# A change to a kernel

A Trainium2 kernel in raw Bass. Each change is traced through the code before it is run; then its result is given, and at the end why.

## The inputs

The reference program's inputs, by name, type and shape:

~~~text
x: float32 [4, 1024, 256]
ctx_768: float32 [4, 64, 192]
L0_xattn_Wq: float32 [256, 256]
L0_xattn_bq: float32 [256]
L0_xattn_Wk: float32 [192, 256]
L0_xattn_bk: float32 [256]
L0_xattn_Wv: float32 [192, 256]
L0_xattn_bv: float32 [256]
L0_ffn_Wg: float32 [8, 256]
L0_ffn_W1: float32 [8, 256, 1024]
L0_ffn_b1: float32 [8, 1024]
L0_ffn_W2: float32 [8, 1024, 256]
L0_ffn_b2: float32 [8, 256]
~~~

## The kernel

This version passes the check below. Parts that the changes do not touch are left out, as marked.

~~~python
from contextlib import ExitStack
import concourse.bass as bass
from concourse import mybir
P = 128
F32 = mybir.dt.float32
F32R = mybir.dt.float32r
BF16 = mybir.dt.bfloat16
I32 = mybir.dt.int32
ALU = mybir.AluOpType
ACT = mybir.ActivationFunctionType
AX = mybir.AxisListType
EPS = 1e-5
ROUNDER = 12582912.0
TOP_K = 2
CAP_RATIO = 1.05
def upto(value):
    return max(value, 0) if isinstance(value, int) else value
def xattn_moe(nc, x, ctx_in, Wq, bq, Wk, bk, Wv, bv, Wg, W1, b1, W2, b2, out):
    B, S, D = x.shape
    T = B * S
    KEYS, CD = ctx_in.shape[1:]
    E, _, H = W1.shape
    C = int(round(TOP_K * T * CAP_RATIO / E))
    TILES = T // P
    PAIRS = TILES // 2
    PB = PAIRS // B
    KD = D // P
    HC = H // P
    CR = CD - P
    ST = -(-C // P)
    UT = 3
    UE = ST // UT
    LAST = (C - (ST - 1) * P + 1) // 2 * 2
    SLOTS = ST * P
    UNITS = E * UE
    BODY = 2 * UE
    ROW = D + E
    NT = E * ST
    KG = KEYS + E
    CH = 8
    assert KD == 2 and PB == 4 and ST % UT == 0 and UE == 3 and KEYS == 64 and P < CD <= 2 * P and TILES % 2 == 0
    with ExitStack() as stack:
        def sb(name, shape, dt=F32):
            return stack.enter_context(nc.sbuf_tensor(name, shape, dt))
        def sem(name):
            return stack.enter_context(nc.semaphore(name))
        rows_dram = nc.dram_tensor("rows_scratch", (T + P, ROW), F32).ap()
        bank = [stack.enter_context(nc.psum_tensor(f"bank{i}", [P, 512], F32)) for i in range(8)]
        ps_xT, ps_score, ps_pT, ps_att = bank[0], bank[1], bank[2], bank[3:5]
        ps_prefix, ps_total, ps_table = bank[5], bank[6], bank[7]
# ... lines 51 to 66 left out
        def tmp(name, shape, dt=F32):
            return early.enter_context(nc.sbuf_tensor(name, shape, dt))
        iota_slot = tmp("iota_slot", [P, P, CH], BF16)
        iota_tile = tmp("iota_tile", [P, NT, CH], BF16)
        tile_no = tmp("tile_no", [P, TILES], BF16)
        iota_e8 = tmp("iota_e8", [P, TILES, E])
        row1 = tmp("row1", [P, 1])
        trash = tmp("trash", [P, NT])
        before = tmp("before", [P, P], BF16)
        ones_bf = tmp("ones_bf", [P, P], BF16)
        ones = tmp("ones", [P, P])
        zeros_bf = tmp("zeros_bf", [P, 4 * NT], BF16)
        mean_w = tmp("mean_w", [P, P])
        minus_half = tmp("minus_half", [P, 2])
        scan_keep = tmp("scan_keep", [P, TOP_K * E, TILES])
        wq_sb = tmp("wq_sb", [P, KD, D])
        wk_sb = tmp("wk_sb", [P, 2, D])
        wv_sb = tmp("wv_sb", [P, 2, ROW])
# ... lines 85 to 131 left out
        gates = tmp("gates", [P, TILES, E])
        best = tmp("best", [P, TOP_K, TILES])
        same = tmp("same", [P, TILES, E])
        choice = tmp("choice", [P, TOP_K, TILES])
        hot = tmp("hot", [P, TOP_K, TILES, E], BF16)
        rest = tmp("rest", [P, TILES, E])
        running = tmp("running", [P, TOP_K * E, TILES])
        place = tmp("place", [P, TOP_K * E, TILES])
        picked = tmp("picked", [P, TOP_K * E, TILES])
        count = tmp("count", [P, TOP_K, TILES])
        over = tmp("over", [P, TOP_K, TILES])
        slot = tmp("slot", [P, TOP_K, TILES])
        tile_f = tmp("tile_f", [P, TOP_K, TILES])
        slot_lo = tmp("slot_lo", [P, TOP_K, TILES], BF16)
        tile_of = tmp("tile_of", [P, TOP_K, TILES], BF16)
        slot_hot = tmp("slot_hot", [P, TOP_K, P, CH], BF16)
        tile_hot = tmp("tile_hot", [P, TOP_K, NT, CH], BF16)
        tokens_hot = tmp("tokens_hot", [P, TOP_K, 2, NT, CH], BF16)
# ... lines 150 to 165 left out
        prep_pe, prep_dve, prep_act = sem("prep_pe"), sem("prep_dve"), sem("prep_act")
        pool_waits, act_waits, dve_waits, pe_waits = sem("pool_waits"), sem("act_waits"), sem("dve_waits"), sem("pe_waits")
        x_in = [sem(f"x_in{i}") for i in range(4)]
        xT_made, xT_copied, scores_made, scores_read = sem("xT_made"), sem("xT_copied"), sem("scores_made"), sem("scores_read")
# ... lines 170 to 177 left out
        gmax_made, gsub_made, gexp_made, gsum_made, ginv_made, gates_made, rows_gated = (
            sem("gmax_made"), sem("gsub_made"), sem("gexp_made"), sem("gsum_made"), sem("ginv_made"),
            sem("gates_made"), sem("rows_gated"))
        route = sem("route")
        counts_made = sem("counts_made")
        tile_hot_made, hot_made, hot_free = sem("tile_hot_made"), sem("hot_made"), sem("hot_free")
        table_made, slots_ready = sem("table_made"), sem("slots_ready")
        w1_in, w2_in = sem("w1_in"), sem("w2_in")
        b2_in = [sem("b2_in0"), sem("b2_in1")]
# ... lines 187 to 197 left out
        def one(view, i):
            if isinstance(i, int):
                return view[i]
            names = "abc"[:len(view.shape) - 1]
            return view[bass.ds(i, 1)].rearrange(f"o {' '.join(names)} -> (o {names[0]}) {' '.join(names[1:])}")
        def cols(ap, start, size):
            return ap[:, start:start + size] if isinstance(start, int) else ap[:, bass.ds(start, size)]
        def steps_of_part1(eng, step):
            for s in range(PB):
                step(0, s, [s - lag >= 0 for lag in range(5)])
            with eng.Fori(1, PAIRS // PB) as it:
                for j in range(PB):
                    step(it, j, [True] * 5)
            for s in range(PAIRS, PAIRS + PB):
                step(PAIRS // PB, s - PAIRS, [s - lag < PAIRS for lag in range(5)])
        def gates_due(it, j):
            return j % 2 == 1 and not (isinstance(it, int) and it == 0)
        def gate_batch(it, j):
            return 2 * it + (j - 3) // 2
        def steps_of_part3(eng, step):
            with eng.Fori(0, UNITS // BODY - 1) as it:
                for u in range(BODY):
                    step(it, u, False)
            for u in range(BODY):
                step(UNITS // BODY - 1, u, True)
        def tile_rows(u, j):
            return LAST if u % UE == UE - 1 and j == UT - 1 else P
        def unit_cols(u):
            return (UT - 1) * P + tile_rows(u, UT - 1)
        block = stack.enter_context(nc.Block())
        @block.sync
        def _(sp):
            def load_x(pair, ring):
                sp.dma_start(x_sb[:, ring, :, 0:D], one(x_pairs, pair)).then_inc(x_in[ring], 16)
            sp.dma_start(ctx_sb[:], ctx_in.rearrange("b k c -> (b k) c").rearrange("(n p) c -> p n c", p=P)).then_inc(attn_in, 16)
            for w, t in ((Wk, wk_sb), (Wv, wv_sb)):
                sp.dma_start(t[:, 0, 0:D], w[0:P, :]).then_inc(attn_in, 16)
                sp.dma_start(t[0:CR, 1, 0:D], w[P:CD, :]).then_inc(attn_in, 16)
            sp.dma_start(wq_sb[:], Wq.rearrange("(k p) h -> p k h", p=P)).then_inc(attn_in, 16)
            with nc.allow_non_contiguous_dma(reason="two columns of 128 biases"):
                sp.dma_start(bq_sb[:], bq.rearrange("(k p) -> p k", p=P)).then_inc(attn_in, 16)
                sp.dma_start(bk_sb[:], bk.rearrange("(k p) -> p k", p=P)).then_inc(attn_in, 16)
                sp.dma_start(bv_col[:], bv.rearrange("(k p) -> p k", p=P)).then_inc(attn_in, 16)
            sp.dma_start(bv_sb[:, 0:D], bv.rearrange("(o d) -> o d", o=1).to_broadcast([P, D])).then_inc(attn_in, 16)
            sp.dma_start(wg_sb[:], Wg).then_inc(wg_in, 16)
            load_x(0, 0)
            sp.dma_start(b1_sb[:], b1.rearrange("e (c p) -> (e c) p", p=P)).then_inc(b1_in, 16)
            sp.wait_ge(zeroed, 1)
            quarter = P // 4
            for i, stored in enumerate(x1_stored + rows_stored):
                sp.dma_start(rows_dram[T + i * quarter:T + (i + 1) * quarter, :], zeros[0:quarter, :]).then_inc(stored, 16)
            def load_w1(e):
                sp.dma_start(w1_raw[:], one(w1_view, e)).then_inc(w1_in, 16)
            def load_w2(e):
                sp.dma_start(w2_raw[:], one(w2_view, e)).then_inc(w2_in, 16)
            def load_b2(e, ring):
                sp.dma_start(b2_wide[:, ring], (b2[e:e + 1] if isinstance(e, int) else b2[bass.ds(e, 1)]).to_broadcast([P, D])).then_inc(b2_in[ring], 16)
            def step1(it, j, on):
                pair = 4 * it + j
                if on[0] and not (isinstance(it, int) and pair == 0):
                    sp.wait_ge(x1_made, upto(pair - 3))
                    load_x(pair, j)
                if on[4]:
                    sp.wait_ge(x1_made, pair - 3)
                    sp.dma_start(one(out_pairs, pair - 4), x1[:, j % 2, :, 0:D]).then_inc(x1_stored[j % 2], 16)
            steps_of_part1(sp, step1)
            load_w1(0)
            load_w2(0)
            load_b2(0, 0)
            def step3(it, u, last):
                e = 2 * it + u // UE
                if last and u >= UE:
                    return
                if u % UE == 0:
                    sp.wait_ge(w1_hi_made, 4 * e + 4)
                    sp.wait_ge(w1_lo_made, 4 * e + 4)
                    load_w1(e + 1)
                    sp.wait_ge(w2_hi_made, 4 * e + 4)
                    sp.wait_ge(w2_lo_made, 4 * e + 4)
                    load_w2(e + 1)
                    sp.wait_ge(y_summed, UT * UE * e + 1)
                    load_b2(e + 1, (u // UE + 1) % 2)
            steps_of_part3(sp, step3)
            sp.wait_ge(y_added, 16 * (UT * UNITS + 1))
        @block.gpsimd
        def _(pool):
            n = 0
            def const(ins):
                nonlocal n
                n += 1
                ins.then_inc(consts, 1)
# ... lines 289 to 300 left out
            pool.wait_ge(zeroed, 3)
            const(pool.affine_select(out=before[:], in_=before[:], compare_op=ALU.is_ge, fill=0.0, base=0, pattern=[[-1, P]], channel_multiplier=1))
            pool.wait_ge(zeroed, 4)
            const(pool.affine_select(out=scan_keep[:], in_=scan_keep[:], compare_op=ALU.is_gt, fill=0.0, base=0, pattern=[[0, TOP_K * E], [1, TILES]], channel_multiplier=0))
            pool.wait_ge(consts, n)
            def step1(it, j, on):
                pair = 4 * it + j
                if on[3]:
                    r, ring = (j - 3) % 2, (j - 3) % 4
                    pool.wait_ge(mv2_made, pair - 2)
                    pool.sem_inc(pool_waits, 1)
                    pool.tensor_scalar(var2[:, r], mv2[:, r, :, 1], 1.0, EPS, ALU.mult, ALU.add)
                    pool.tensor_scalar(nmean2[:, r], mv2[:, r, :, 0], -1.0, 0.0, ALU.mult, ALU.add).then_inc(var2_made, 1)
                    pool.wait_ge(var2_made, pair - 2)
                    pool.tensor_tensor(rstd2[:, r], var2[:, r], minus_half[:], ALU.pow).then_inc(rstd2_made, 1)
                    pool.wait_ge(rstd2_made, pair - 2)
                    pool.tensor_tensor(shift2[:, r], nmean2[:, r], rstd2[:, r], ALU.mult).then_inc(shift2_made, 1)
                    pool.wait_ge(shift2_made, pair - 2)
                    pool.wait_ge(rows_stored[ring // 2], 16 * (it + (j - 3) // 4 + 1))
                    pool.sem_inc(pool_waits, 1)
                    for t in range(2):
                        ins = pool.tensor_scalar(rows[:, ring, t], x1[:, r, t], rstd2[:, r, t:t + 1], shift2[:, r, t:t + 1], ALU.mult, ALU.add)
                    ins.then_inc(rows_made, 1)
                if on[0]:
                    r = j % 2
                    pool.wait_ge(mv1_made, pair + 1)
                    pool.wait_ge(score_scaled, upto(pair - 1))
                    pool.sem_inc(pool_waits, 1)
                    pool.tensor_scalar(var1[:, r], mv1[:, r, :, 1], 1.0, EPS, ALU.mult, ALU.add).then_inc(var1_made, 1)
                    pool.wait_ge(var1_made, pair + 1)
                    pool.tensor_tensor(rstd1[:, r], var1[:, r], minus_half[:], ALU.pow).then_inc(rstd1_made, 1)
            steps_of_part1(pool, step1)
            def w1_low(e, par):
                w1h, w1l, raw = (a[:].rearrange("p k (b h) -> p (k b) h", b=2) for a in (w1_hi[par], w1_lo[par], w1_raw))
                for b in range(4):
                    pool.wait_ge(w1_hi_made, 4 * e + b + 1)
                    pool.tensor_tensor(w1l[:, b], raw[:, b], w1h[:, b].bitcast(F32), ALU.subtract).then_inc(w1_lo_made, 1)
            def w2_low(e, par):
                w2h, w2l, raw = (a[:].rearrange("p (b c) d -> p b (c d)", b=4) for a in (w2_hi[par], w2_lo[par], w2_raw))
                for b in range(4):
                    pool.wait_ge(w2_hi_made, 4 * e + b + 1)
                    pool.tensor_tensor(w2l[:, b], raw[:, b], w2h[:, b].bitcast(F32), ALU.subtract).then_inc(w2_lo_made, 1)
            pool.wait_ge(w1_in, 16)
            w1_low(0, 0)
            pool.wait_ge(w2_in, 16)
            w2_low(0, 0)
            def gather(it, u):
                ring, index = u % 3, u % BODY
                unit = BODY * it + u
                pool.tensor_copy(unit_token[:, index], cols(slot_token, UT * unit, UT)).then_inc(unit_token_made, 1)
                pool.wait_ge(unit_token_made, unit + 1)
                pool.sem_inc(pool_waits, 1)
                for j in range(UT):
                    n_rows = tile_rows(u, j)
                    pool.indirect_dma_start(
                        gathered[0:n_rows, ring, j, :], None, rows_dram[:, :],
                        bass.IndirectOffsetOnAxis(ap=unit_token[0:n_rows, index, j:j + 1], axis=0),
                    ).then_inc(rows_in[ring], 16)
            for ring in range(2):
                pool.wait_ge(rows_stored[ring], 16 * (PAIRS // 4 + 1))
            for ring in range(2):
                pool.wait_ge(x1_stored[ring], 16 * (PAIRS // 2 + 1))
            pool.wait_ge(slots_ready, 1)
            for u in range(3):
# ... lines 365 to 389 left out
        def _(act):
            act.wait_ge(prep_dve, 6)
            for n, part in ((0, P), (1, CR)):
                act.copy(ctxT_twice[0:part, n], ctxT[0:part, n, :].rearrange("p (b o k) -> p b o k", b=B, o=1).to_broadcast([part, B, 2, KEYS])).then_inc(prep_act, 1)
            def step1(it, j, on):
                pair = 4 * it + j
                if on[2]:
                    r = j % 2
                    act.wait_ge(pT_made, upto(pair - 1))
                    act.wait_ge(att_made, upto(pair - 3))
                    act.copy(pT[:, r], ps_pT[:, 0:P]).then_inc(pT_copied, 1)
                if on[0]:
                    r = j % 2
                    act.wait_ge(xT_made, pair + 1)
                    act.wait_ge(scores_made, upto(pair - 1))
                    act.copy(xT[:, r], ps_xT[:].rearrange("p (k t) -> p k t", k=KD)).then_inc(xT_copied, 1)
                if on[1]:
                    act.wait_ge(scores_read, pair)
                    act.copy(x_sb[:, (j - 1) % 4, :, D:ROW], ps_score[:, 0:2 * KG].rearrange("p (t c) -> p t c", t=2)[:, :, KEYS:KG]).then_inc(xg_copied, 1)
                if on[1]:
                    r = (j - 1) % 2
                    act.wait_ge(score_scaled, pair)
                    act.wait_ge(pT_made, upto(pair - 2))
                    act.wait_ge(pinv_made, upto(pair - 2))
                    for t in range(2):
                        ins = act.activation(prob[:, r, t], score[:, r, t], ACT.Exp, bias=nmax[:, r, t:t + 1], accum_out=psum_row[:, r, t:t + 1])
                    ins.then_inc(probs_made, 1)
                if gates_due(it, j):
                    act.wait_ge(gsub_made, gate_batch(it, j))
                    act.activation(gexp[:, j // 2], gsub[:, j // 2], ACT.Exp).then_inc(gexp_made, 1)
                if on[1] and j in (1, 2):
                    v_to, v_made = (v_first, v_first_made) if j == 1 else (v_rest, v_rest_made)
                    v_now = v_sb[:, it] if isinstance(it, int) else v_sb[:, bass.ds(it, 1)].rearrange("p o d -> p (o d)")
                    act.wait_ge(prep_dve, 27)
                    act.wait_ge(att_made, upto(pair - 2))
                    act.sem_inc(act_waits, 1)
                    act.copy(v_to[:], v_now).then_inc(v_made, 1)
                if gates_due(it, j):
                    act.wait_ge(rows_gated, gate_batch(it, j))
                    act.dma_start(one(rows_batches, gate_batch(it, j) - 1), rows[:, j - 1:j + 1].rearrange("p n t d -> p (n t) d")).then_inc(rows_stored[j // 2], 16)
            steps_of_part1(act, step1)
            def w1_high(e, par, b):
                w1h, raw = (a[:].rearrange("p k (b h) -> p (k b) h", b=2) for a in (w1_hi[par], w1_raw))
                act.copy(w1h[:, b], raw[:, b]).then_inc(w1_hi_made, 1)
            def w2_high(e, par, b):
                w2h, raw = (a[:].rearrange("p (b c) d -> p b (c d)", b=4) for a in (w2_hi[par], w2_raw))
                act.copy(w2h[:, b], raw[:, b]).then_inc(w2_hi_made, 1)
# ... lines 437 to 439 left out
            act.wait_ge(w2_in, 16)
            for b in range(4):
                w2_high(0, 0, b)
            def input_high(it, u):
                unit, N = BODY * it + u, unit_cols(u)
                for k in range(KD):
                    act.wait_ge(turned, unit + 1)
                    act.wait_ge(up_made, upto(HC * (unit - 1) + 1))
                    act.copy(in_hi[u % 2][:, k, 0:N], ps_turn[k][:, 0:N]).then_inc(in_hi_made, 1)
            def gelu(it, u, c):
                unit, N = BODY * it + u, unit_cols(u)
                e, chunk = 2 * it + u // UE, HC * u + c
                n = HC * unit + c
                act.wait_ge(up_made, n + 2)
                act.wait_ge(h_lo_made, upto(n - 2))
                act.sem_inc(act_waits, 1)
                act.activation(h_f32[:, chunk % 3, 0:N], ps_up[chunk % 3][:, 0:N], ACT.Gelu, bias=cols(b1T, HC * e + c, 1)).then_inc(gelu_made, 1)
            act.wait_ge(prep_dve, 16)
            input_high(0, 0)
# ... lines 459 to 480 left out
        def _(dve):
# ... lines 482 to 484 left out
            dve.memset(ones[:], 1.0).then_inc(zeroed, 1)
            dve.memset(before[:], -1.0).then_inc(zeroed, 1)
            dve.memset(scan_keep[:], 1.0).then_inc(zeroed, 1)
            dve.memset(ones_bf[:], 1.0).then_inc(zeroed, 1)
            dve.memset(mean_w[:], 1.0 / D).then_inc(zeroed, 1)
            dve.memset(zeros_bf[:], 0.0).then_inc(zeroed, 1)
            dve.memset(gathered[:], 0.0).then_inc(zeroed, 1)
            done = 0
            def prep(ins):
                nonlocal done
                done += 1
                ins.then_inc(prep_dve, 1)
# ... lines 497 to 534 left out
            def values():
                dve.wait_ge(prep_pe, 9)
                dve.wait_ge(prep_dve, 21)
                for b in range(B):
                    prep(dve.tensor_tensor(v_sb[:, b], bank[(5, 6, 7, 3)[b]][:, 0:ROW], bv_sb[:], ALU.add))
            def step1(it, j, on):
                pair = 4 * it + j
                if on[3]:
                    r, ring = (j - 3) % 2, (j - 3) % 4
# ... lines 544 to 561 left out
                if gates_due(it, j):
                    r, batch = j // 2, gate_batch(it, j)
                    logits = rows[:, j - 1:j + 1, :, D:ROW].rearrange("p n t e -> p (n t) e")
                    dve.wait_ge(rows_made, pair - 2)
                    dve.tensor_reduce(gmax[:, r], logits, AX.X, ALU.max).then_inc(gmax_made, 1)
                    dve.wait_ge(gmax_made, batch)
                    dve.tensor_tensor(gsub[:, r], logits, gmax[:, r].rearrange("p (t o) -> p t o", o=1).to_broadcast([P, 4, E]), ALU.subtract).then_inc(gsub_made, 1)
                if on[2]:
                    r = j % 2
                    dve.wait_ge(probs_made, upto(pair - 1))
                    dve.reciprocal(pinv[:, r], psum_row[:, r]).then_inc(pinv_made, 1)
                if on[1]:
# ... lines 574 to 581 left out
                    dve.wait_ge(scores_read, pair)
                    dve.tensor_reduce(nmax[:, r], score[:, r], AX.X, ALU.max, negate=True).then_inc(score_scaled, 1)
                if on[0]:
                    r, ring = j % 2, j % 4
# ... lines 586 to 595 left out
                if gates_due(it, j):
                    r, batch = j // 2, gate_batch(it, j)
                    dve.wait_ge(gexp_made, batch)
                    dve.tensor_reduce(gsum[:, r], gexp[:, r], AX.X, ALU.add).then_inc(gsum_made, 1)
                    dve.wait_ge(gsum_made, batch)
                    dve.reciprocal(ginv[:, r], gsum[:, r]).then_inc(ginv_made, 1)
# ... lines 602 to 604 left out
                    inv = ginv[:, r].rearrange("p (t o) -> p t o", o=1).to_broadcast([P, 4, E])
                    dve.tensor_tensor(rows[:, j - 1:j + 1, :, D:ROW].rearrange("p n t e -> p (n t) e"), gexp[:, r], inv, ALU.mult).then_inc(rows_gated, 1)
                    dve.tensor_tensor(to, gexp[:, r], inv, ALU.mult).then_inc(gates_made, 1)
                if isinstance(it, int) and it == 0 and j == 1:
                    values()
            steps_of_part1(dve, step1)
            n = 0
            def then(ins):
                nonlocal n
                n += 1
                ins.then_inc(route, 1)
                dve.wait_ge(route, n)
            def wide(ap):
                return ap.rearrange("p (t o) -> p t o", o=1).to_broadcast([P, TILES, E])
            dve.wait_ge(gates_made, PAIRS // 2)
            left = gates
            for k in range(TOP_K):
                then(dve.tensor_reduce(best[:, k], left[:], AX.X, ALU.max))
                then(dve.tensor_tensor(same[:], left[:], wide(best[:, k]), ALU.is_equal))
                then(dve.tensor_tensor(same[:], same[:], iota_e8[:], ALU.mult))
                then(dve.tensor_reduce(choice[:, k], same[:], AX.X, ALU.min))
                then(dve.tensor_tensor(hot[:, k], iota_e8[:], wide(choice[:, k]), ALU.is_equal))
                if k == 0:
                    then(dve.scalar_tensor_tensor(out=rest[:], in0=hot[:, 0], scalar=-2.0, in1=gates[:], op0=ALU.mult, op1=ALU.add))
                    left = rest
            hot_view = hot[:].rearrange("p k t e -> p k e t")
            dve.wait_ge(counts_made, 1)
            then(dve.tensor_tensor_scan(running[:].rearrange("p m t -> p (m t)"), scan_keep[:].rearrange("p m t -> p (m t)"), ps_total[:], 0.0, ALU.mult, ALU.add))
            then(dve.tensor_tensor(place[:].rearrange("p m t -> p (m t)"), running[:].rearrange("p m t -> p (m t)"), ps_prefix[:], ALU.add))
            for k in range(TOP_K):
                dve.tensor_tensor(picked[:, k * E:(k + 1) * E], place[:, k * E:(k + 1) * E], hot_view[:, k], ALU.mult)
            then(dve.tensor_copy(same[:], rest[:]))
            for k in range(TOP_K):
                ins = dve.tensor_reduce(count[:, k], picked[:, k * E:(k + 1) * E].rearrange("p e t -> p t e"), AX.X, ALU.add)
            then(ins)
            dve.tensor_scalar(over[:], count[:], float(C), 4.0 * NT, ALU.is_ge, ALU.mult)
            dve.scalar_tensor_tensor(out=slot[:, 0], in0=choice[:, 0], scalar=float(SLOTS), in1=count[:, 0], op0=ALU.mult, op1=ALU.add)
            then(dve.scalar_tensor_tensor(out=slot[:, 1], in0=choice[:, 1], scalar=float(SLOTS), in1=count[:, 1], op0=ALU.mult, op1=ALU.subtract))
            dve.tensor_scalar(slot[:, 0], slot[:, 0], float(SLOTS * E), None, ALU.add)
            then(dve.tensor_scalar(slot[:, 1], slot[:, 1], float(SLOTS * E + C - 1), None, ALU.add))
            then(dve.tensor_scalar(tile_f[:], slot[:], -(P - 1) / 2.0, 1.0 / P, ALU.add, ALU.mult))
            then(dve.tensor_scalar(tile_f[:], tile_f[:], ROUNDER, -ROUNDER, ALU.add, ALU.add))
            dve.scalar_tensor_tensor(out=slot_lo[:], in0=tile_f[:], scalar=-float(P), in1=slot[:], op0=ALU.mult, op1=ALU.add)
            then(dve.tensor_tensor(tile_of[:], tile_f[:], over[:], ALU.add))
            with dve.Fori(0, TILES // CH) as it:
                for k in range(TOP_K):
                    def of_chunk(row, size):
                        return cols(row, CH * it, CH).rearrange("p (o n) -> p o n", o=1).to_broadcast([P, size, CH])
                    dve.wait_ge(hot_free, 2 * it + k + 1)
                    dve.tensor_tensor(tile_hot[:, k], iota_tile[:], of_chunk(tile_of[:, k], NT), ALU.is_equal).then_inc(tile_hot_made, 1)
                    dve.tensor_tensor(slot_hot[:, k], iota_slot[:], of_chunk(slot_lo[:, k], P), ALU.is_equal)
                    dve.wait_ge(tile_hot_made, 2 * it + k + 1)
                    dve.tensor_scalar(tokens_hot[:, k, 0], tile_hot[:, k], row1[:], None, ALU.mult)
                    dve.tensor_tensor(tokens_hot[:, k, 1], tile_hot[:, k], of_chunk(tile_no, NT), ALU.mult).then_inc(hot_made, 1)
            dve.wait_ge(table_made, 1)
            then(dve.tensor_copy(table[:].rearrange("p k a c -> p (k a c)"), ps_table[:, 0:4 * NT]))
            then(dve.scalar_tensor_tensor(out=table0[:], in0=table[:, :, 1], scalar=float(P), in1=table[:, :, 0], op0=ALU.mult, op1=ALU.add))
            then(dve.scalar_tensor_tensor(out=table1[:], in0=table0[:, 0], scalar=0.0, in1=table0[:, 1], op0=ALU.is_equal, op1=ALU.mult))
            then(dve.tensor_tensor(table1[:], table1[:], table0[:, 0], ALU.add))
            then(dve.scalar_tensor_tensor(out=table2[:], in0=table1[:], scalar=0.0, in1=trash[:], op0=ALU.is_equal, op1=ALU.mult))
            dve.scalar_tensor_tensor(out=slot_token[:], in0=table1[:], scalar=-1.0, in1=table2[:], op0=ALU.add, op1=ALU.add).then_inc(slots_ready, 1)
            def input_low(it, u):
                unit, N, ring = BODY * it + u, unit_cols(u), u % 3
                e = 2 * it + u // UE
                for k in range(KD):
                    dve.wait_ge(in_hi_made, KD * unit + k + 1)
                    dve.tensor_tensor(in_lo[u % 2][:, k, 0:N], ps_turn[k][:, 0:N], in_hi[u % 2][:, k, 0:N].bitcast(F32), ALU.subtract).then_inc(in_lo_made, 1)
                gate = gathered[:, ring, :, D + e:D + e + 1] if isinstance(e, int) else gathered[:, ring, :, bass.ds(D + e, 1)]
                dve.wait_ge(y_ready, upto(UT * (unit - 2) + 1))
                dve.tensor_copy(gate_of[:, ring], gate.rearrange("p j o -> p (j o)")).then_inc(gate_copied, 1)
            def hidden_parts(it, u):
                unit, N = BODY * it + u, unit_cols(u)
                dve.wait_ge(down_made, upto(UT * (unit - 1) + 1))
                def low(c):
                    chunk = HC * u + c
                    dve.wait_ge(h_hi_made, HC * unit + c + 1)
                    dve.tensor_tensor(h_lo[u % 2][:, c, 0:N], h_f32[:, chunk % 3, 0:N], h_hi[u % 2][:, c, 0:N].bitcast(F32), ALU.subtract).then_inc(h_lo_made, 1)
                for c in range(HC):
                    chunk = HC * u + c
                    dve.wait_ge(gelu_made, HC * unit + c + 1)
                    dve.tensor_copy(h_hi[u % 2][:, c, 0:N], h_f32[:, chunk % 3, 0:N]).then_inc(h_hi_made, 1)
                    if c:
                        low(c - 1)
# ... lines 688 to 691 left out
            def step3(it, u, last):
# ... lines 693 to 700 left out
                for j in range(UT):
                    m, tile = tile_rows(u, j), UT * unit + j
                    dve.wait_ge(down_made, tile + 2)
                    dve.tensor_tensor(y_sum[0:m, j], ps_y[j][0:m, 0:D], b2_wide[0:m, par], ALU.add).then_inc(y_summed, 1)
                    dve.wait_ge(y_summed, tile + 2)
                    dve.tensor_scalar(y_out[0:m, j], y_sum[0:m, j], gate_of[0:m, u % 3, j:j + 1], None, ALU.mult).then_inc(y_ready, 1)
            steps_of_part3(dve, step3)
        @block.tensor
        def _(pe):
# ... lines 710 to 757 left out
            def values():
                pe.wait_ge(prep_dve, 23)
                pe.wait_ge(prep_act, 2)
                for b in range(B):
                    to = bank[(5, 6, 7, 3)[b]][:, 0:ROW]
                    pe.matmul(to, ctxT_twice[:, 0, b].rearrange("p o k -> p (o k)"), wv_sb[:, 0, :], start=True, stop=False)
                    ins = pe.matmul(to, ctxT_twice[0:CR, 1, b].rearrange("p o k -> p (o k)"), wv_sb[0:CR, 1, :], start=False, stop=True)
                ins.then_inc(prep_pe, 1)
            def step1(it, j, on):
                pair = 4 * it + j
                if on[1]:
                    r, start = (j - 1) % 2, KG * it + KG * ((j - 1) // 4)
                    pe.wait_ge(xT_copied, pair)
                    pe.wait_ge(scores_read, upto(pair - 1))
                    pe.wait_ge(xg_copied, upto(pair - 1))
                    for t in range(2):
                        for k in range(KD):
                            ins = pe.matmul(ps_score[:, t * KG:(t + 1) * KG], xT[:, r, k, t * P:(t + 1) * P],
                                            cols(a_sb[:, k].rearrange("p b c -> p (b c)"), start, KG), start=(k == 0), stop=(k == KD - 1))
                    ins.then_inc(scores_made, 1)
                if on[2]:
                    r = j % 2
                    pe.wait_ge(probs_made, upto(pair - 1))
                    pe.wait_ge(pT_copied, upto(pair - 2))
                    pe.sem_inc(pe_waits, 1)
                    pe.transpose(ps_pT[:, 0:P], prob[:, r].rearrange("p t k -> p (t k)"), ident[:]).then_inc(pT_made, 1)
                if on[0]:
                    pe.wait_ge(x_in[j % 4], 16 * (it + 1))
                    pe.wait_ge(xT_copied, pair)
                    for k in range(KD):
                        for t in range(2):
                            at = k * 2 * P + t * P
                            ins = pe.transpose(ps_xT[:, at:at + P], x_sb[:, j % 4, t, k * P:(k + 1) * P], ident[:])
                    ins.then_inc(xT_made, 1)
                    if isinstance(it, int) and it == 0 and j == 1:
                        values()
                if on[2]:
                    r = j % 2
                    v = v_first if j == 2 else v_rest
                    if j == 2:
                        pe.wait_ge(v_first_made, it + 1)
                    if j == 3:
                        pe.wait_ge(v_rest_made, it + 1)
                    pe.wait_ge(pT_copied, upto(pair - 1))
                    pe.wait_ge(x1_made, upto(pair - 2))
                    pe.sem_inc(pe_waits, 1)
                    for t in range(2):
                        half = slice(t * KEYS, (t + 1) * KEYS)
                        ins = pe.matmul(ps_att[t][:, 0:ROW], pT[half, r, :], v[half], start=True, stop=True)
                    ins.then_inc(att_made, 1)
            pe.wait_ge(prep_dve, 23)
            steps_of_part1(pe, step1)
            pe.wait_ge(route, 11)
            moving = hot[:].rearrange("p k t e -> p k e t")
            for k in range(TOP_K):
                half = slice(k * E * TILES, (k + 1) * E * TILES)
                pe.matmul(ps_total[:, half], ones_bf[:], moving[:, k], start=True, stop=True)
                ins = pe.matmul(ps_prefix[:, half], before[:], moving[:, k], start=True, stop=True)
            ins.then_inc(counts_made, 1)
            pe.matmul(ps_table[:, 0:4 * NT], zeros_bf[:, 0:P], zeros_bf[:], start=True, stop=False, skip_group_check=True)
            with pe.Fori(0, TILES // CH) as it:
                for k in range(TOP_K):
                    tokens = tokens_hot[:, k].rearrange("p a c n -> p n (a c)")
                    pe.wait_ge(hot_made, 2 * it + k + 1)
                    for n in range(CH):
                        ins = pe.matmul(ps_table[:, 2 * k * NT:2 * (k + 1) * NT], slot_hot[:, k, :, n], tokens[:, n], start=False, stop=False, skip_group_check=True)
                    ins.then_inc(hot_free, 1)
            pe.matmul(ps_table[:, 0:4 * NT], zeros_bf[:, 0:P], zeros_bf[:], start=False, stop=True, skip_group_check=True).then_inc(table_made, 1)
            def turn(it, u):
                unit, ring = BODY * it + u, u % 3
                pe.wait_ge(rows_in[ring], 16 * UT * (2 * it + u // 3 + 1))
                pe.wait_ge(in_lo_made, KD * unit)
                for k in range(KD):
                    for j in range(UT):
                        m = tile_rows(u, j)
                        ins = pe.transpose(ps_turn[k][:, j * P:j * P + m], gathered[0:m, ring, j, k * P:(k + 1) * P], ident[0:m, 0:m])
                ins.then_inc(turned, 1)
# ... lines 835 to 871 left out
            def step3(it, u, last):
                if not last or u + 1 < BODY:
                    up(it, u + 1)
                if not last or u + 2 < BODY:
                    turn(it, u + 2)
                down(it, u)
            steps_of_part3(pe, step3)
_INS = ["x", "ctx_768", "L0_xattn_Wq", "L0_xattn_bq", "L0_xattn_Wk", "L0_xattn_bk", "L0_xattn_Wv", "L0_xattn_bv",
        "L0_ffn_Wg", "L0_ffn_W1", "L0_ffn_b1", "L0_ffn_W2", "L0_ffn_b2"]
def kernel(**inputs):
# ... lines 882 to 887 left out
    for name in _INS:
        a = _np.ascontiguousarray(inputs[name])
        arrays[f"in_{name}_dram"] = a
        args.append(nc.dram_tensor(f"in_{name}_dram", a.shape, _mybir.dt.from_np(a.dtype), kind="ExternalInput").ap())
    B, S, D = inputs["x"].shape
    args.append(nc.dram_tensor("out_0_dram", (B * S + P, D), _mybir.dt.float32, kind="ExternalOutput").ap())
# ... lines 894 to 897 left out
~~~

## The check

Each version is built for the chip and then run in the instruction-level simulator with its race detector on. The run must end, and the outputs must be finite and agree with the reference within bounds. A version can fail by a data race, a semaphore race, a deadlock, NaN or inf, wrong values, a read of memory that it has not written, or a refusal by the build. The simulator fills memory that was never written with NaN and refuses most reads of bytes that still belong to an earlier tile.

## Change 1, to the kernel above

~~~diff
--- before.py
+++ after.py
@@ -38,6 +38,8 @@
     NT = E * ST
     KG = KEYS + E
     CH = 8
+    EARLY = TILES - CH
+    CHOICES = TOP_K * E
     assert KD == 2 and PB == 4 and ST % UT == 0 and UE == 3 and KEYS == 64 and P < CD <= 2 * P and TILES % 2 == 0
     with ExitStack() as stack:
         def sb(name, shape, dt=F32):
@@ -78,7 +80,7 @@
         zeros_bf = tmp("zeros_bf", [P, 4 * NT], BF16)
         mean_w = tmp("mean_w", [P, P])
         minus_half = tmp("minus_half", [P, 2])
-        scan_keep = tmp("scan_keep", [P, TOP_K * E, TILES])
+        scan_keep = tmp("scan_keep", [P, CHOICES * (TILES + 1)])
         wq_sb = tmp("wq_sb", [P, KD, D])
         wk_sb = tmp("wk_sb", [P, 2, D])
         wv_sb = tmp("wv_sb", [P, 2, ROW])
@@ -135,9 +137,10 @@
         choice = tmp("choice", [P, TOP_K, TILES])
         hot = tmp("hot", [P, TOP_K, TILES, E], BF16)
         rest = tmp("rest", [P, TILES, E])
-        running = tmp("running", [P, TOP_K * E, TILES])
-        place = tmp("place", [P, TOP_K * E, TILES])
-        picked = tmp("picked", [P, TOP_K * E, TILES])
+        running = tmp("running", [P, CHOICES * (TILES + 1)])
+        late_total = tmp("late_total", [P, CHOICES, CH + 1])
+        place = tmp("place", [P, CHOICES, TILES])
+        picked = tmp("picked", [P, CHOICES, TILES])
         count = tmp("count", [P, TOP_K, TILES])
         over = tmp("over", [P, TOP_K, TILES])
         slot = tmp("slot", [P, TOP_K, TILES])
@@ -180,6 +183,7 @@
             sem("gates_made"), sem("rows_gated"))
         route = sem("route")
         counts_made = sem("counts_made")
+        token_rows_made = sem("token_rows_made")
         tile_hot_made, hot_made, hot_free = sem("tile_hot_made"), sem("hot_made"), sem("hot_free")
         table_made, slots_ready = sem("table_made"), sem("slots_ready")
         w1_in, w2_in = sem("w1_in"), sem("w2_in")
@@ -220,10 +224,18 @@
                     step(it, u, False)
             for u in range(BODY):
                 step(UNITS // BODY - 1, u, True)
+        def scan_rows(buf):
+            at = CHOICES * EARLY
+            return ((buf[:, 0:at].rearrange("p (m t) -> p m t", m=CHOICES), EARLY),
+                    (buf[:, at:at + CHOICES * (CH + 1)].rearrange("p (m t) -> p m t", m=CHOICES), CH + 1))
+        def count_cols(ps, late):
+            at = CHOICES * EARLY
+            return ps[:, at:at + CHOICES * CH] if late else ps[:, 0:at]
         def tile_rows(u, j):
             return LAST if u % UE == UE - 1 and j == UT - 1 else P
         def unit_cols(u):
             return (UT - 1) * P + tile_rows(u, UT - 1)
+        routed = []
         block = stack.enter_context(nc.Block())
         @block.sync
         def _(sp):
@@ -301,7 +313,8 @@
             pool.wait_ge(zeroed, 3)
             const(pool.affine_select(out=before[:], in_=before[:], compare_op=ALU.is_ge, fill=0.0, base=0, pattern=[[-1, P]], channel_multiplier=1))
             pool.wait_ge(zeroed, 4)
-            const(pool.affine_select(out=scan_keep[:], in_=scan_keep[:], compare_op=ALU.is_gt, fill=0.0, base=0, pattern=[[0, TOP_K * E], [1, TILES]], channel_multiplier=0))
+            for keep, n_tiles in scan_rows(scan_keep):
+                const(pool.affine_select(out=keep, in_=keep, compare_op=ALU.is_gt, fill=0.0, base=0, pattern=[[0, CHOICES], [1, n_tiles]], channel_multiplier=0))
             pool.wait_ge(consts, n)
             def step1(it, j, on):
                 pair = 4 * it + j
@@ -391,6 +404,11 @@
             act.wait_ge(prep_dve, 6)
             for n, part in ((0, P), (1, CR)):
                 act.copy(ctxT_twice[0:part, n], ctxT[0:part, n, :].rearrange("p (b o k) -> p b o k", b=B, o=1).to_broadcast([part, B, 2, KEYS])).then_inc(prep_act, 1)
+            def token_rows(chunk):
+                for k in range(TOP_K):
+                    act.wait_ge(tile_hot_made, 2 * chunk + k + 1)
+                    act.wait_ge(hot_free, 2 * chunk + k + 1)
+                    act.activation(tokens_hot[:, k, 0], tile_hot[:, k], ACT.Copy, scale=row1[:]).then_inc(token_rows_made, 1)
             def step1(it, j, on):
                 pair = 4 * it + j
                 if on[2]:
@@ -424,6 +442,9 @@
                     act.wait_ge(att_made, upto(pair - 2))
                     act.sem_inc(act_waits, 1)
                     act.copy(v_to[:], v_now).then_inc(v_made, 1)
+                if isinstance(it, int) and it == PAIRS // PB and j == 2:
+                    with act.Fori(0, EARLY // CH - 1) as chunk:
+                        token_rows(chunk)
                 if gates_due(it, j):
                     act.wait_ge(rows_gated, gate_batch(it, j))
                     act.dma_start(one(rows_batches, gate_batch(it, j) - 1), rows[:, j - 1:j + 1].rearrange("p n t d -> p (n t) d")).then_inc(rows_stored[j // 2], 16)
@@ -440,6 +461,8 @@
             act.wait_ge(w2_in, 16)
             for b in range(4):
                 w2_high(0, 0, b)
+            token_rows(EARLY // CH - 1)
+            token_rows(EARLY // CH)
             def input_high(it, u):
                 unit, N = BODY * it + u, unit_cols(u)
                 for k in range(KD):
@@ -537,6 +560,60 @@
                 dve.wait_ge(prep_dve, 21)
                 for b in range(B):
                     prep(dve.tensor_tensor(v_sb[:, b], bank[(5, 6, 7, 3)[b]][:, 0:ROW], bv_sb[:], ALU.add))
+            n = 0
+            def then(ins):
+                nonlocal n
+                n += 1
+                ins.then_inc(route, 1)
+                dve.wait_ge(route, n)
+            def choose(k, t0, t1):
+                def wide(ap):
+                    return ap.rearrange("p (t o) -> p t o", o=1).to_broadcast([P, t1 - t0, E])
+                left = (gates, rest)[k][:, t0:t1]
+                some = same[:, t0:t1]
+                then(dve.tensor_reduce(best[:, k, t0:t1], left, AX.X, ALU.max))
+                then(dve.tensor_tensor(some, left, wide(best[:, k, t0:t1]), ALU.is_equal))
+                then(dve.tensor_tensor(some, some, iota_e8[:, t0:t1], ALU.mult))
+                then(dve.tensor_reduce(choice[:, k, t0:t1], some, AX.X, ALU.min))
+                then(dve.tensor_tensor(hot[:, k, t0:t1], iota_e8[:, t0:t1], wide(choice[:, k, t0:t1]), ALU.is_equal))
+                if k == 0:
+                    then(dve.scalar_tensor_tensor(out=rest[:, t0:t1], in0=hot[:, 0, t0:t1], scalar=-2.0, in1=gates[:, t0:t1], op0=ALU.mult, op1=ALU.add))
+            def slots(t0, t1):
+                late = t0 > 0
+                total, prefix = count_cols(ps_total, late), count_cols(ps_prefix, late)
+                (run, n_run), (keep, _) = scan_rows(running)[late], scan_rows(scan_keep)[late]
+                dve.wait_ge(counts_made, late + 1)
+                if late:
+                    dve.tensor_copy(late_total[:, :, 0], scan_rows(running)[0][0][:, :, EARLY - 1])
+                    then(dve.tensor_copy(late_total[:, :, 1:], total.rearrange("p (m t) -> p m t", m=CHOICES)))
+                    total = late_total[:].rearrange("p m t -> p (m t)")
+                then(dve.tensor_tensor_scan(run.rearrange("p m t -> p (m t)"), keep.rearrange("p m t -> p (m t)"), total, 0.0, ALU.mult, ALU.add))
+                then(dve.tensor_tensor(place[:, :, t0:t1], run[:, :, n_run - (t1 - t0):], prefix.rearrange("p (m t) -> p m t", m=CHOICES), ALU.add))
+                for k in range(TOP_K):
+                    ins = dve.tensor_tensor(picked[:, k * E:(k + 1) * E, t0:t1], place[:, k * E:(k + 1) * E, t0:t1], hot[:, k, t0:t1].rearrange("p t e -> p e t"), ALU.mult)
+                then(ins)
+                for k in range(TOP_K):
+                    ins = dve.tensor_reduce(count[:, k, t0:t1], picked[:, k * E:(k + 1) * E, t0:t1].rearrange("p e t -> p t e"), AX.X, ALU.add)
+                then(ins)
+                cut = slice(t0, t1)
+                dve.tensor_scalar(over[:, :, cut], count[:, :, cut], float(C), 4.0 * NT, ALU.is_ge, ALU.mult)
+                dve.scalar_tensor_tensor(out=slot[:, 0, cut], in0=choice[:, 0, cut], scalar=float(SLOTS), in1=count[:, 0, cut], op0=ALU.mult, op1=ALU.add)
+                then(dve.scalar_tensor_tensor(out=slot[:, 1, cut], in0=choice[:, 1, cut], scalar=float(SLOTS), in1=count[:, 1, cut], op0=ALU.mult, op1=ALU.subtract))
+                dve.tensor_scalar(slot[:, 0, cut], slot[:, 0, cut], float(SLOTS * E), None, ALU.add)
+                then(dve.tensor_scalar(slot[:, 1, cut], slot[:, 1, cut], float(SLOTS * E + C - 1), None, ALU.add))
+                then(dve.tensor_scalar(tile_f[:, :, cut], slot[:, :, cut], -(P - 1) / 2.0, 1.0 / P, ALU.add, ALU.mult))
+                then(dve.tensor_scalar(tile_f[:, :, cut], tile_f[:, :, cut], ROUNDER, -ROUNDER, ALU.add, ALU.add))
+                dve.scalar_tensor_tensor(out=slot_lo[:, :, cut], in0=tile_f[:, :, cut], scalar=-float(P), in1=slot[:, :, cut], op0=ALU.mult, op1=ALU.add)
+                then(dve.tensor_tensor(tile_of[:, :, cut], tile_f[:, :, cut], over[:, :, cut], ALU.add))
+            def one_hots(chunk):
+                for k in range(TOP_K):
+                    def of_chunk(row, size):
+                        return cols(row, CH * chunk, CH).rearrange("p (o n) -> p o n", o=1).to_broadcast([P, size, CH])
+                    dve.wait_ge(hot_free, 2 * chunk + k + 1)
+                    dve.tensor_tensor(tile_hot[:, k], iota_tile[:], of_chunk(tile_of[:, k], NT), ALU.is_equal).then_inc(tile_hot_made, 1)
+                    dve.tensor_tensor(slot_hot[:, k], iota_slot[:], of_chunk(slot_lo[:, k], P), ALU.is_equal)
+                    dve.wait_ge(tile_hot_made, 2 * chunk + k + 1)
+                    dve.tensor_tensor(tokens_hot[:, k, 1], tile_hot[:, k], of_chunk(tile_no, NT), ALU.mult).then_inc(hot_made, 1)
             def step1(it, j, on):
                 pair = 4 * it + j
                 if on[3]:
@@ -607,55 +684,23 @@
                     dve.tensor_tensor(to, gexp[:, r], inv, ALU.mult).then_inc(gates_made, 1)
                 if isinstance(it, int) and it == 0 and j == 1:
                     values()
+                if isinstance(it, int) and it == PAIRS // PB and j < 2:
+                    if j == 0:
+                        dve.wait_ge(gates_made, EARLY // 4)
+                    choose(j, 0, EARLY)
+                if isinstance(it, int) and it == PAIRS // PB and j == 2:
+                    routed.append(n)
+                    slots(0, EARLY)
+                    with dve.Fori(0, EARLY // CH - 1) as chunk:
+                        one_hots(chunk)
             steps_of_part1(dve, step1)
-            n = 0
-            def then(ins):
-                nonlocal n
-                n += 1
-                ins.then_inc(route, 1)
-                dve.wait_ge(route, n)
-            def wide(ap):
-                return ap.rearrange("p (t o) -> p t o", o=1).to_broadcast([P, TILES, E])
             dve.wait_ge(gates_made, PAIRS // 2)
-            left = gates
-            for k in range(TOP_K):
-                then(dve.tensor_reduce(best[:, k], left[:], AX.X, ALU.max))
-                then(dve.tensor_tensor(same[:], left[:], wide(best[:, k]), ALU.is_equal))
-                then(dve.tensor_tensor(same[:], same[:], iota_e8[:], ALU.mult))
-                then(dve.tensor_reduce(choice[:, k], same[:], AX.X, ALU.min))
-                then(dve.tensor_tensor(hot[:, k], iota_e8[:], wide(choice[:, k]), ALU.is_equal))
-                if k == 0:
-                    then(dve.scalar_tensor_tensor(out=rest[:], in0=hot[:, 0], scalar=-2.0, in1=gates[:], op0=ALU.mult, op1=ALU.add))
-                    left = rest
-            hot_view = hot[:].rearrange("p k t e -> p k e t")
-            dve.wait_ge(counts_made, 1)
-            then(dve.tensor_tensor_scan(running[:].rearrange("p m t -> p (m t)"), scan_keep[:].rearrange("p m t -> p (m t)"), ps_total[:], 0.0, ALU.mult, ALU.add))
-            then(dve.tensor_tensor(place[:].rearrange("p m t -> p (m t)"), running[:].rearrange("p m t -> p (m t)"), ps_prefix[:], ALU.add))
-            for k in range(TOP_K):
-                dve.tensor_tensor(picked[:, k * E:(k + 1) * E], place[:, k * E:(k + 1) * E], hot_view[:, k], ALU.mult)
-            then(dve.tensor_copy(same[:], rest[:]))
-            for k in range(TOP_K):
-                ins = dve.tensor_reduce(count[:, k], picked[:, k * E:(k + 1) * E].rearrange("p e t -> p t e"), AX.X, ALU.add)
-            then(ins)
-            dve.tensor_scalar(over[:], count[:], float(C), 4.0 * NT, ALU.is_ge, ALU.mult)
-            dve.scalar_tensor_tensor(out=slot[:, 0], in0=choice[:, 0], scalar=float(SLOTS), in1=count[:, 0], op0=ALU.mult, op1=ALU.add)
-            then(dve.scalar_tensor_tensor(out=slot[:, 1], in0=choice[:, 1], scalar=float(SLOTS), in1=count[:, 1], op0=ALU.mult, op1=ALU.subtract))
-            dve.tensor_scalar(slot[:, 0], slot[:, 0], float(SLOTS * E), None, ALU.add)
-            then(dve.tensor_scalar(slot[:, 1], slot[:, 1], float(SLOTS * E + C - 1), None, ALU.add))
-            then(dve.tensor_scalar(tile_f[:], slot[:], -(P - 1) / 2.0, 1.0 / P, ALU.add, ALU.mult))
-            then(dve.tensor_scalar(tile_f[:], tile_f[:], ROUNDER, -ROUNDER, ALU.add, ALU.add))
-            dve.scalar_tensor_tensor(out=slot_lo[:], in0=tile_f[:], scalar=-float(P), in1=slot[:], op0=ALU.mult, op1=ALU.add)
-            then(dve.tensor_tensor(tile_of[:], tile_f[:], over[:], ALU.add))
-            with dve.Fori(0, TILES // CH) as it:
-                for k in range(TOP_K):
-                    def of_chunk(row, size):
-                        return cols(row, CH * it, CH).rearrange("p (o n) -> p o n", o=1).to_broadcast([P, size, CH])
-                    dve.wait_ge(hot_free, 2 * it + k + 1)
-                    dve.tensor_tensor(tile_hot[:, k], iota_tile[:], of_chunk(tile_of[:, k], NT), ALU.is_equal).then_inc(tile_hot_made, 1)
-                    dve.tensor_tensor(slot_hot[:, k], iota_slot[:], of_chunk(slot_lo[:, k], P), ALU.is_equal)
-                    dve.wait_ge(tile_hot_made, 2 * it + k + 1)
-                    dve.tensor_scalar(tokens_hot[:, k, 0], tile_hot[:, k], row1[:], None, ALU.mult)
-                    dve.tensor_tensor(tokens_hot[:, k, 1], tile_hot[:, k], of_chunk(tile_no, NT), ALU.mult).then_inc(hot_made, 1)
+            choose(0, EARLY, TILES)
+            choose(1, EARLY, TILES)
+            routed.append(n)
+            one_hots(EARLY // CH - 1)
+            slots(EARLY, TILES)
+            one_hots(EARLY // CH)
             dve.wait_ge(table_made, 1)
             then(dve.tensor_copy(table[:].rearrange("p k a c -> p (k a c)"), ps_table[:, 0:4 * NT]))
             then(dve.scalar_tensor_tensor(out=table0[:], in0=table[:, :, 1], scalar=float(P), in1=table[:, :, 0], op0=ALU.mult, op1=ALU.add))
@@ -807,21 +852,30 @@
                     ins.then_inc(att_made, 1)
             pe.wait_ge(prep_dve, 23)
             steps_of_part1(pe, step1)
-            pe.wait_ge(route, 11)
-            moving = hot[:].rearrange("p k t e -> p k e t")
-            for k in range(TOP_K):
-                half = slice(k * E * TILES, (k + 1) * E * TILES)
-                pe.matmul(ps_total[:, half], ones_bf[:], moving[:, k], start=True, stop=True)
-                ins = pe.matmul(ps_prefix[:, half], before[:], moving[:, k], start=True, stop=True)
-            ins.then_inc(counts_made, 1)
-            pe.matmul(ps_table[:, 0:4 * NT], zeros_bf[:, 0:P], zeros_bf[:], start=True, stop=False, skip_group_check=True)
-            with pe.Fori(0, TILES // CH) as it:
+            def counts(t0, t1):
+                late = t0 > 0
+                pe.wait_ge(route, routed[late])
+                for k in range(TOP_K):
+                    half = slice(k * E * (t1 - t0), (k + 1) * E * (t1 - t0))
+                    moving = hot[:, k, t0:t1].rearrange("p t e -> p e t")
+                    pe.matmul(count_cols(ps_total, late)[:, half], ones_bf[:], moving, start=True, stop=True)
+                    ins = pe.matmul(count_cols(ps_prefix, late)[:, half], before[:], moving, start=True, stop=True)
+                ins.then_inc(counts_made, 1)
+            def add_to_table(chunk):
                 for k in range(TOP_K):
                     tokens = tokens_hot[:, k].rearrange("p a c n -> p n (a c)")
-                    pe.wait_ge(hot_made, 2 * it + k + 1)
+                    pe.wait_ge(hot_made, 2 * chunk + k + 1)
+                    pe.wait_ge(token_rows_made, 2 * chunk + k + 1)
                     for n in range(CH):
                         ins = pe.matmul(ps_table[:, 2 * k * NT:2 * (k + 1) * NT], slot_hot[:, k, :, n], tokens[:, n], start=False, stop=False, skip_group_check=True)
                     ins.then_inc(hot_free, 1)
+            counts(0, EARLY)
+            pe.matmul(ps_table[:, 0:4 * NT], zeros_bf[:, 0:P], zeros_bf[:], start=True, stop=False, skip_group_check=True)
+            with pe.Fori(0, EARLY // CH - 1) as chunk:
+                add_to_table(chunk)
+            counts(EARLY, TILES)
+            add_to_table(EARLY // CH - 1)
+            add_to_table(EARLY // CH)
             pe.matmul(ps_table[:, 0:4 * NT], zeros_bf[:, 0:P], zeros_bf[:], start=False, stop=True, skip_group_check=True).then_inc(table_made, 1)
             def turn(it, u):
                 unit, ring = BODY * it + u, u % 3
~~~

### Trace

**Step 1. Hunks in order.**
- Constants `EARLY = TILES - CH` and `CHOICES = TOP_K * E`.
- `scan_keep` and `running` become flat, `CHOICES * (TILES + 1)` columns. `late_total` is new.
- New semaphore `token_rows_made`.
- Helpers `scan_rows` and `count_cols`, and a list `routed`.
- Pool: one `affine_select` on `scan_keep` becomes two, so `consts` ends one higher.
- Act: `token_rows` writes `tokens_hot[:, k, 0]`. It covers part of the chunks in the tail of part 1 and two after `w2_high`.
- Vector: `then`, `choose`, `slots` and `one_hots` are defined before `step1`. Early routing runs in tail steps 0 to 2, late routing after part 1. The filler copy `same <- rest` goes.
- PE: `counts` twice on banks 5 and 6, and `add_to_table` on bank 7 in a loop plus two calls.

**Step 2. Sizes.** `values()` raises `prep_dve` from 23 to the 27 that Act waits for, so B=4, PAIRS=16 and TILES=32. `ps_total[:]` has 512 columns = 2·E·32, so E=8 and CHOICES=16. EARLY=24 and `EARLY // CH - 1` = 2, so the loops do chunks 0 and 1 and the calls do 2 and 3. C=1075, ST=9, NT=72. `scan_rows` splits 528 columns into 384 (16×24) and 144 (16×9), exactly 16·33. `count_cols` splits 512 into 384 and 128.

**Step 3. Are the gates of tiles 0..23 ready?** `gate_batch(3, 3)` = 6, so six batches of 4 tiles are done when tail step 0 ends. The wait is `gates_made, EARLY // 4` = 6. Batch 7 at tail j=1 writes tiles 24..27, while `choose(1, 0, 24)` reads only `rest[:, 0:24]`. Batch 8 comes at j=3, and the final wait for 8 precedes the late choices. The slices are disjoint and the counts agree.

**Step 4. Route counts.** `choose(0)` gives 6 and `choose(1)` gives 5, so `routed[0]`=11, read at j=2 before `slots`. `slots(0, 24)` adds 9: scan, place, picked, count, two for slot, two for tile_f, and tile_of, reaching 20. The late choices add 11, so `routed[1]`=31. PE waits for 11 and 31; each follows the last `hot` write of its part. The list is filled in the vector function, which stands before the tensor function. `step1` in the vector function is partly left out, so whether it rebinds `n` cannot be seen.

**Step 5. Can the tail deadlock?** Vector at tail j=2 waits `counts_made >= 1`, which PE issues only after its whole part 1. PE's last part 1 work is tail j=1 (`on[2]`, pair 17). Its attention matmul waits `x1_made >= 15`, supplied by vector at j=1 (pair index 14). `probs_made` 16 comes from Act at j=0, and `pT_copied` 16 from Act at j=1. None needs vector j=2, so PE reaches `counts(0, EARLY)`.

Act must reach its tail j=2 loop. At j=1 it needs `gsub_made` 7 and `rows_gated` 7, both from vector j=1. At j=2 its other conditions are off. Its j=3 wait for `gsub_made` 8 stands after the loop, as vector's j=3 work does. Pool's last rows store test in part 1 is `rows_stored[1] >= 64`: the zero store plus batches 2, 4 and 6, all earlier.

A count remains: vector at tail j=3 waits `rows_made >= 17` with 16 printed pool increments. That is in the passing code, so a starting increment lies in an unprinted line; the wait is not altered.

**Step 6. The one-hot ring.** `hot_free` must reach 1 and 2 before any table matmul, also in the old code, so two starting increments exist unseen. With them:
- Chunk 0: waits 1 and 2, met at the start. Vector makes `tile_hot`, Act makes its half, and PE waits `hot_made` and `token_rows_made` at 1 and 2, then raises `hot_free` to 3 and 4.
- Chunk 1: waits 3 and 4; afterwards 5 and 6.
- Chunk 2: waits 5 and 6, freed before PE stops at `counts(EARLY, TILES)`. That wait, 31, comes from vector before `one_hots(2)`.
- `slots(24, 32)` waits `counts_made` 2, which PE can issue.
- Chunk 3: waits 7 and 8, freed by chunk 2.

Act reaches `token_rows(2)` after `w1_in` and `w2_in`. SP loads those after `x1_made` 16, given by vector at j=2. No cycle appears here.

**Step 7. Does vector overwrite `tile_hot` under Act's read?** Chunk c+1 of vector waits `hot_free >= 2(c+1)+k+1`, meaning PE finished chunk c, k. PE had waited `token_rows_made, 2 * chunk + k + 1`, which Act attaches to the reading activation. The read is ordered by that pair. In the other direction, Act's write to `tokens_hot[:, k, 0]` over PE's previous read waits on `hot_free` itself. Vector writes index 1 and Act index 0: different bytes.

**Step 8. Is `row1` written before Act reads it?** Its writer is left out. If it is a pool constant, pool waits `consts, n` before part 1, and vector's later work follows pool's `rows_made` at each gate batch. Act comes after `tile_hot_made` from vector. If vector wrote it, the same semaphore orders it. The raised `consts` count matters likewise: even if a hidden wait kept the old number, the second `affine_select` is complete before pool's part 1, hence before the late scan.

**Step 9. Act operand legality.** The Trainium skill (ScalarE: Activation LUTs) gives scale as an immediate or a per-partition pointer. `row1` is [P, 1] fp32, and input and output are [P, 72, 8] bf16 in SBUF. Products are 0 or a row number up to 128, exact in bf16. How the builder treats Copy with a pointer scale is not printed; no rule shown forbids it.

**Step 10. Banks.** PE's late counts write banks 5 and 6. Vector's early reads of both precede route 31 on its queue, and during the late matmuls vector runs `one_hots(2)`, which touches SBUF only. Reads resume after `counts_made` 2. The Trainium skill (PSUM) says `first_mm` clears bits over a bank and keeps the data. No count group accumulates after its single matmul, and `ps_table` accumulates in bank 7, which no count matmul touches. Banks 3 and 4 serve the attention tail, so the early counts cannot collide with vector's `x1` work.

**Step 11. Late scan values.** Keep is 0 at t=0 of each row of 9, so the state restarts with `late_total[:, :, 0]`, the early running total at column 23. Columns 1..8 add the tile totals. `run[:, :, 9 - 8:]` takes columns 1..8, giving inclusive totals over all 32 tiles, as one scan would. Early: `run[:, :, 0:]`. Both fills of `late_total` precede the `then` wait on the second. Writers of `place`, `picked`, `count`, `slot`, `tile_f`, `slot_lo` and `tile_of` cover 0..23, then 24..31. `one_hots(2)` reads tiles 16..23, already written.

**Step 12. The removed filler copy.** It carried the increment after the two `picked` products. Now `then(ins)` puts it on the second product and waits. The Trainium skill calls the vector queue strict FIFO, so the first product is behind it too; `count` reads after the wait.

**Step 13. Space and reuse.** Growth is 64+64+576 = 704 bytes per partition, and the total cannot be formed. Buffers overlaying the early set are left out. Part 3 inputs follow `slots_ready`, which follows `table_made`, which follows PE's waits on `token_rows_made` 8, so Act's new reads end before gathered work.

**Step 14. Weighing.** No fault was found. The riskiest new access is Act's read of `tile_hot` against vector's rewrite, closed by `pe.wait_ge(token_rows_made, 2 * chunk + k + 1)` before the `hot_free` increment. What remains is unseen: the space total, the builder's view of the Copy scale, and hidden uses of `n`. The forecast is a pass.

Verdict before the run: it passes the check (chance of passing: 85 in 100).

### Result

The version passed the check.

## Why change 1 passed

A near version deadlocked:

~~~text
DeadlockException: Deadlock detected!
simulate(): machine quiescent with 26 timeline(s) still parked — deadlock:
  core 0 I-1235: parked on SemWait { wait: SyncWait { sync_type: semaphore, id: 145, ant_name: Some("gsub_made"), wait_mode: sem_ge_imm, wait_value: Some(8), wait_reg: None }, receive_overhead_ns: 8 }
  core 0 I-170: parked on SemWait { wait: SyncWait { sync_type: semaphore, id: 163, ant_name: Some("w1_hi_made"), wait_mode: sem_ge_reg, wait_value: None, wait_reg: Some("SP_tmp_167") }, receive_overhead_ns: 0 }
[cut]
~~~

From that version to this one:

~~~diff
--- before.py
+++ after.py
@@ -405,4 +405,9 @@
             for n, part in ((0, P), (1, CR)):
                 act.copy(ctxT_twice[0:part, n], ctxT[0:part, n, :].rearrange("p (b o k) -> p b o k", b=B, o=1).to_broadcast([part, B, 2, KEYS])).then_inc(prep_act, 1)
+            def token_rows(chunk):
+                for k in range(TOP_K):
+                    act.wait_ge(tile_hot_made, 2 * chunk + k + 1)
+                    act.wait_ge(hot_free, 2 * chunk + k + 1)
+                    act.activation(tokens_hot[:, k, 0], tile_hot[:, k], ACT.Copy, scale=row1[:]).then_inc(token_rows_made, 1)
             def step1(it, j, on):
                 pair = 4 * it + j
@@ -438,13 +443,11 @@
                     act.sem_inc(act_waits, 1)
                     act.copy(v_to[:], v_now).then_inc(v_made, 1)
+                if isinstance(it, int) and it == PAIRS // PB and j == 2:
+                    with act.Fori(0, EARLY // CH - 1) as chunk:
+                        token_rows(chunk)
                 if gates_due(it, j):
                     act.wait_ge(rows_gated, gate_batch(it, j))
                     act.dma_start(one(rows_batches, gate_batch(it, j) - 1), rows[:, j - 1:j + 1].rearrange("p n t d -> p (n t) d")).then_inc(rows_stored[j // 2], 16)
             steps_of_part1(act, step1)
-            def token_rows(chunk):
-                for k in range(TOP_K):
-                    act.wait_ge(tile_hot_made, 2 * chunk + k + 1)
-                    act.wait_ge(hot_free, 2 * chunk + k + 1)
-                    act.activation(tokens_hot[:, k, 0], tile_hot[:, k], ACT.Copy, scale=row1[:]).then_inc(token_rows_made, 1)
             def w1_high(e, par, b):
                 w1h, raw = (a[:].rearrange("p k (b h) -> p (k b) h", b=2) for a in (w1_hi[par], w1_raw))
@@ -459,6 +462,4 @@
             for b in range(4):
                 w2_high(0, 0, b)
-            with act.Fori(0, EARLY // CH - 1) as chunk:
-                token_rows(chunk)
             token_rows(EARLY // CH - 1)
             token_rows(EARLY // CH)
~~~

The version could most easily have broken in Act's place for the first two `token_rows` chunks. At tail j=2 vector runs `one_hots` for chunks 0 and 1. Until PE adds chunk 0 it stops at `dve.wait_ge(hot_free, 2 * chunk + k + 1)`: at value 3 (chunk 1, k=0) if `hot_free` starts at 2, at value 2 (chunk 0, k=1) if it starts at 1. PE raises `hot_free` in chunk 0 only after `pe.wait_ge(token_rows_made, 2 * chunk + k + 1)`, and only Act raises `token_rows_made`.

This version puts Act's loop under `it == PAIRS // PB and j == 2`, before its tail j=3 step. Of the gate batches, Act needs none later than batch 7 before it, and vector gives that batch's semaphores at j=1.

The near version had the loop after the four `w2_high` calls. Act then meets `act.wait_ge(gsub_made, gate_batch(it, j))` first: `gate_batch` at it=4, j=3 is 8, the value on which I-1235 is parked. Vector makes the eighth `gsub_made` at j=3, behind its j=2 loop. The ring is vector, PE, Act, vector. I-170, likely SP's wait before `load_w1(e + 1)`, follows from it: Act never reaches `w1_high`.

The rule comes from the code: each engine runs its stream in order, and these waits form a cycle unless Act's early rows come before its wait for 8. The message confirms the parked Act wait; the vector and PE waits are in the cut part, so those two are likely.

On a chip. No chip run of this version is shown, and a pass in the simulator leaves that open.

The trace in hindsight. Step 5 decided it: "Its j=3 wait for `gsub_made` 8 stands after the loop, as vector's j=3 work does". Steps 6 and 7 close the rest of the ring.

Step 6 is false in "`hot_free` must reach 1 and 2 before any table matmul". With value 1, the k=0 one-hots of chunk 0 pass, PE adds them and raises it to 2, and k=1 passes. The code therefore needs at least one starting increment, not two. The ordering and the ring hold with either.

The other numbers recount: 6 batches, route 11, 20 and 31, 64 for `rows_stored[1]`, 704 bytes.

Steps 4, 6, 8, 9 and 13 rested partly on left-out lines or unseen builder behaviour. The pass settles, for build and simulator, the space, the Copy scale and the route counts.

To carry over. When part of a loop's work moves to another engine and the loop starts early in a software pipeline's tail, walk each engine's stream in order. Check that the helper's share comes before its next wait on something the looping engine makes only after the loop.
